# A change to a kernel

A Trainium2 kernel in raw Bass. Each change is traced through the code before it is run; then its result is given, and at the end why.

## The inputs

The reference program's inputs, by name, type and shape:

~~~text
x: float32 [2, 1024, 256]
ctx_1024: float32 [2, 64, 256]
mask_BxSxS2_bk1: bool [2, 1024, 64]
L0_attn_w_q: float32 [16, 256, 64]
L0_attn_w_k: float32 [16, 256, 64]
L0_attn_w_v: float32 [16, 256, 64]
L0_attn_w_o: float32 [1024, 256]
L0_xattn_W_kv: float32 [256, 512]
L0_xattn_b_kv: float32 [512]
L0_xattn_W_q: float32 [256, 256]
L0_xattn_b_q: float32 [256]
L0_xattn_W1: float32 [256, 1024]
L0_xattn_b1: float32 [1024]
L0_xattn_W2: float32 [1024, 256]
L0_xattn_b2: float32 [256]
L0_ffn_Wr: float32 [256, 8]
L0_ffn_br: float32 [8]
L0_ffn_W1: float32 [8, 256, 1024]
L0_ffn_b1: float32 [8, 1024]
L0_ffn_W2: float32 [8, 1024, 256]
L0_ffn_b2: float32 [8, 256]
L1_attn_W_qkv: float32 [256, 768]
L1_attn_b_qkv: float32 [768]
L1_attn_W_proj: float32 [256, 256]
L1_attn_b_proj: float32 [256]
L1_xattn_wq: float32 [256, 256]
L1_xattn_wk: float32 [256, 256]
L1_xattn_wv: float32 [256, 256]
L1_xattn_wo: float32 [256, 256]
L1_ffn_clip_x: float32 [1]
L1_ffn_clip_down: float32 [1]
L1_ffn_w_gate: float32 [704, 256]
L1_ffn_w_up: float32 [704, 256]
L1_ffn_w_down: float32 [256, 704]
~~~

## The kernel

This version passes the check below. Parts that the changes do not touch are left out, as marked.

~~~python
from contextlib import ExitStack
import concourse.bass as bass
from concourse import mybir
F32 = mybir.dt.float32
FR = mybir.dt.float32r
BF = mybir.dt.bfloat16
U8 = mybir.dt.uint8
I32 = mybir.dt.int32
ALU = mybir.AluOpType
ACT = mybir.ActivationFunctionType
AX = mybir.AxisListType
B, S, D, T = 2, 1024, 256, 2048
NT = T // 128
EPS = 1e-5
class Token:
    def __init__(self, lane):
        self.lane, self.wanted, self.value = lane, False, None
class Lane:
    def __init__(self, name, sem):
        self.name, self.sem, self.items = name, sem, []
    def do(self, fn, *need):
        t = Token(self)
        for n in need:
            if n is not None:
                n.wanted = True
        self.items.append((fn, [n for n in need if n is not None], t))
        return t
    def number(self):
        v = 0
        for _, _, t in self.items:
            if isinstance(t, DmaToken):
                continue
            if t.wanted:
                v += 1
                t.value = v
# ... lines 36 to 53 left out
    def __init__(self, sem, value):
        self.sem, self.value, self.wanted = sem, value, True
class DmaSems:
    def __init__(self, sems):
        self.sems, self.n, self.last = sems, 0, [None] * len(sems)
    def start(self, lane, out, in_, *need):
        k = self.n % len(self.sems)
        t = DmaToken(self.sems[k], 16 * (self.n // len(self.sems) + 1))
        need = [x for x in need if x is not None]
        if self.last[k] is not None:
            need.append(self.last[k])
        for x in need:
            x.wanted = True
        lane.items.append((lambda e: e.dma_start(out, in_), need, t))
        self.last[k] = t
        self.n += 1
        return t
def program(nc, A, out, upto=99):
    ctx = ExitStack()
    with ctx:
        def sem(name):
            return ctx.enter_context(nc.semaphore(name))
        PE, AC, VE, GP, SP = (Lane(n, sem(f"done_{n}")) for n in ("pe", "act", "dve", "pool", "sp"))
# ... lines 77 to 79 left out
        def sb(c, name, shape, dt=F32):
            return c.enter_context(nc.sbuf_tensor(name, shape, dt))
        PS = ctx.enter_context(nc.psum_tensor("PS", [128, 8, 512], F32))
        def mm(o, l, r, start, stop, *need, shared=False):
            return PE.do(lambda e: e.matmul(o, l, r, start=start, stop=stop, skip_group_check=shared), *need)
        def mm3(o, l, r, lo, first, last, *need, shared=False):
            (lh, ll), (rh, rl) = l, r
            mm(o, lh, rh, first, False, *need, shared=shared)
            mm(o, ll, rh, False, False, shared=shared)
            return mm(o, lh, rl, False, last, shared=shared)
        ident = sb(ctx, "ident", [128, 128])
        identb = sb(ctx, "identb", [128, 128], BF)
        X = sb(ctx, "X", [128, NT, D])
# ... lines 93 to 103 left out
        C_BK, C_BQ, C_B1, C_MB1, C_LQ, C_LK = 0, 2, 4, 12, 76, 80
        def turn(xh, xl, tile0, n, bank, tX, tfree, col0=None):
            done = []
            col0 = tile0 * 128 if col0 is None else col0
            freed = [None, None]
            for i in range(0, n, 2):
                bk = bank[(i // 2) % 2]
                fr = freed[(i // 2) % 2]
                for j in range(2):
                    for k in range(2):
                        src = X[:, tile0 + i + j, k * 128:(k + 1) * 128]
                        dst = PS[:, bk, k * 256 + j * 128:k * 256 + (j + 1) * 128]
                        t = PE.do(lambda e, dst=dst, src=src: e.transpose(dst, src, ident[:, :]),
                                  tX[i + j], t_ident, fr, tfree)
                c = col0 + i * 128
                ps = PS[:, bk, :].rearrange("p (k n) -> p k n", k=2)
                h, lo = xh[:, :, c:c + 256], xl[:, :, c:c + 256]
                a = AC.do(lambda e, h=h, ps=ps: e.activation(h, ps, ACT.Copy), t, tfree)
                v = VE.do(lambda e, h=h, lo=lo, ps=ps: e.tensor_tensor(lo, ps, h.bitcast(F32), ALU.subtract), a)
                freed[(i // 2) % 2] = v
                done += [v, v]
            return done
# ... lines 126 to 130 left out
            def chain(fn):
                def step():
                    c["t"] = VE.do(fn, c["t"])
                return step
            def stats(j, t):
                def step():
                    c["t"] = VE.do(lambda e: e.bn_stats(st_s[:, j, :], X[:, j, :]), t)
                return step
            def aggr(j):
                def step():
                    c["a"] = VE.do(lambda e: e.bn_aggr(st_a[:, j, :], st_s[:, j, :]), c["t"])
                    if j == hi - 1:
                        c["t"] = c["a"]
                return step
            def apply(j):
                def step():
                    res[j] = VE.do(lambda e: e.tensor_scalar(
                        X[:, j, :], X[:, j, :], st_a[:, j, 0:1], st_r[:, 0, j:j + 1], ALU.subtract, ALU.mult), c["t"])
                return step
# ... lines 150 to 158 left out
        def norm(tiles, tY):
            res = {}
            for step in norm_steps(tiles, tY, res):
                step()
            return [res[j] for j in tiles]
        def split(hi, lo, raw, *need):
            a = GP.do(lambda e: e.tensor_copy(hi, raw), *need)
            return GP.do(lambda e: e.tensor_tensor(lo, raw, hi.bitcast(F32), ALU.subtract), a)
        def split_v(hi, lo, raw, *need):
            a = VE.do(lambda e: e.tensor_copy(hi, raw), *need)
            return VE.do(lambda e: e.tensor_tensor(lo, raw, hi.bitcast(F32), ALU.subtract), a)
        tX = [t_x[j // 4] for j in range(NT)]
        def l0_attention(tX):
            c = ExitStack()
            xh, xl = sb(c, "a_xh", [128, 2, S], FR), sb(c, "a_xl", [128, 2, S], FR)
            V = sb(c, "a_V", [128, 8, 1024])
            Z = sb(c, "a_Z", [128, 8, S])
            QS = [[sb(c, f"a_QS{i}{j}", [128, S], FR) for j in range(2)] for i in range(2)]
            KH = [[sb(c, f"a_KH{i}{j}", [128, S], FR) for j in range(2)] for i in range(2)]
            KL = [[sb(c, f"a_KL{i}{j}", [128, S], FR) for j in range(2)] for i in range(2)]
            P = [sb(c, f"a_P{i}", [128, S]) for i in range(3)]
            PT = [sb(c, f"a_PT{i}", [128, 8, 512]) for i in range(2)]
# ... lines 181 to 192 left out
            SB = [0, 2]
            TB = 4
            ZB = 6
            wfree, wr_free = [None], [None]
            def weights(src, split=split):
                r = ld.start(SP, wr[:, :], src, wr_free[0])
                s = split(wh[:, :], wl[:, :], wr[:, :], r, wfree[0])
                wr_free[0] = s
                return s
            xfree = vfree = zfree = pfree = yfree = None
            outX = list(tX)
            for b in range(B):
# ... lines 205 to 229 left out
                def proj(p, u, w, PB, free):
# ... lines 231 to 238 left out
                    R = [slice(0, 64), slice(64, 128)]
# ... lines 240 to 353 left out
        tX = l0_attention(tX)
# ... lines 355 to 358 left out
        xh, xl = sb(ctx, "xh", [128, 2, T], FR), sb(ctx, "xl", [128, 2, T], FR)
        def add_row(tX, r, *need):
            return [GP.do(lambda e, j=j: e.tensor_tensor(X[:, j, :], X[:, j, :], rows[:, r, :], ALU.add),
                          tX[j], t_rows, *need) for j in range(NT)]
        def turned(tX, free):
            return turn(xh, xl, 0, NT, [6, 7], tX, free)
        early = ctx
# ... lines 366 to 372 left out
        def l1_prepare(old):
            ready1["wp"] = ld.start(SP, s_wp[:, :, :], A["s_wp"].rearrange("(g p) n -> p g n", p=128), old)
            ready1["bm"] = ld.start(SP, s_bm[:, :], A["s_bm"], old)
            r = ld.start(SP, s_wr[:, :], A["s_wv"], old)
            ready1["wv"] = t = split(s_vh[:, :], s_vl[:, :], s_wr[:, :], r, old)
            r = ld.start(SP, s_wr[:, :], A["s_wqk"][0], t)
            ready1["w"] = t = split(s_wh[:, :], s_wl[:, :], s_wr[:, :], r, old)
            ready1["next"] = ld.start(SP, s_wr[:, :], A["s_wqk"][1], t)
            z0 = GP.do(lambda e: e.memset(s_V1[:, :, :, 16:32], 0.0), old)
            ready1["V"] = GP.do(lambda e: e.memset(s_V1[:, :, :, 16:17], 1.0), z0)
        def l0_rest(tX):
            cm = ExitStack()
# ... lines 385 to 401 left out
            E = s_V1[:, 0:2, :, :].rearrange("p a h n -> p (a h n)").rearrange("p (j n) -> p j n", n=64)
            sm = sb(c, "c_sm", [128, 3, NT])
            kp = "(k p) n -> p k n"
            old = tX[-1]
            d = lambda o, i: ld.start(SP, o, i, old)
            t_wq = d(wq[:, :, :], A["c_wq"].rearrange(kp, p=128))
            t_wkv = d(wkv[:, :, :], A["c_wkv"].rearrange(kp, p=128))
            t_ct = d(ct[:, :, :], A["ctxT"].rearrange(kp, p=128))
            t_wr = d(wr[:, :, :], A["m_wr"].rearrange(kp, p=128))
            t_b2 = d(b2[:, :], A["m_b2"])
            s_wq = split_v(wqh[:, :, :], wql[:, :, :], wq[:, :, :], t_wq, old)
            s_wr = split_v(wrh[:, :, :], wrl[:, :, :], wr[:, :, :], t_wr, old)
            rawfree = [None, None]
            def load(W, w1, w2, used):
                a = ld.start(SP, raw1[:, :, :], w1.rearrange(kp, p=128), old, rawfree[0])
                b = ld.start(SP, raw2[:, :, :], w2.rearrange(kp, p=128), old, rawfree[1])
                rawfree[0] = split(W["w1h"][:, :, :], W["w1l"][:, :, :], raw1[:, :, :], a, old, used)
                rawfree[1] = split(W["w2h"][:, :, :], W["w2l"][:, :, :], raw2[:, :, :], b, old, used)
                return rawfree[1]
            ready = {-1: load(Ws[0], A["c_w1"], A["c_w2"], None)}
            tx = turned(tX, old)
            xb = add_row(tx, 1)
            ready[0] = load(Ws[1], A["m_w1"][0], A["m_w2"][0], None)
            for m in range(2):
                for k in range(2):
                    t = mm(PS[:, 0, m * 128:(m + 1) * 128], wkv[:, k, m * 128:(m + 1) * 128], ct[:, k, :],
                           k == 0, k == 1, t_wkv, t_ct, old)
            for m in range(2):
                tk = AC.do(lambda e, m=m: e.activation(kT[:, m, :], PS[:, 0, m * 128:(m + 1) * 128], ACT.Identity,
                                                       bias=cols[:, C_BK + m:C_BK + m + 1]), t, t_cols, old)
            for b in range(B):
# ... lines 433 to 435 left out
            for b in range(B):
                tv = VE.do(lambda e, b=b: e.tensor_tensor(v[:, b, :], PS[0:64, 1, b * 256:(b + 1) * 256],
                                                          rows[0:64, 0, :], ALU.add), t, t_rows, old)
            n, fr, tq = 0, {2: None, 3: None, 4: None}, {}
            for g in range(4):
                for m in range(2):
# ... lines 442 to 444 left out
                    for k in range(2):
                        t = mm3(PS[:, bk, :], (wqh[:, k, ms], wql[:, k, ms]), (xh[:, k, cs], xl[:, k, cs]), None,
                                k == 0, k == 1, s_wq, tx[4 * g + 3], fr[bk])
                    fr[bk] = AC.do(lambda e, m=m, cs=cs, bk=bk: e.activation(
                        qT[:, m, cs], PS[:, bk, :], ACT.Identity, bias=cols[:, C_BQ + m:C_BQ + m + 1]), t, t_cols)
                tq[g] = fr[bk]
            ta = {}
            for b in range(B):
                for j in range(8):
                    jj = 8 * b + j
                    for k in range(2):
                        t = mm(PS[:, 5, j * 64:(j + 1) * 64], qT[:, k, jj * 128:(jj + 1) * 128],
                               kT[:, k, b * 64:(b + 1) * 64], k == 0, k == 1, tq[jj // 4], tk,
                               ta.get("d0") if b else None)
                ps = PS[:, 5, :].rearrange("p (j n) -> p j n", j=8)
# ... lines 460 to 499 left out
            S_ = lambda i, h: sc[:, i, 8 * h:8 * h + 8]
            MX, LO, DM, TM, FL, SU, GG, DH = range(8)
# ... lines 502 to 515 left out
                def total(tau):
                    v(lambda e: e.tensor_tensor(dd, l, bc(tau), ALU.subtract))
                    v(lambda e: e.scalar_tensor_tensor(dd, dd, 0.0, dd, ALU.max, ALU.mult))
                    v(lambda e: e.tensor_reduce(s_(SU), dd, AX.X, ALU.add))
# ... lines 520 to 533 left out
            def turn_pair(j):
                for i in range(2):
                    for k in range(2):
                        t = PE.do(lambda e, i=i, k=k: e.transpose(
                            PS[:, 7, k * 256 + i * 128:k * 256 + (i + 1) * 128], X[:, j + i, k * 128:(k + 1) * 128],
                            ident[:, :]), tX[j + i], b7[0])
                cs = slice(j * 128, (j + 2) * 128)
                ps = PS[:, 7, :].rearrange("p (k n) -> p k n", k=2)
                a = AC.do(lambda e: e.activation(xh[:, :, cs], ps, ACT.Copy), t)
                b7[0] = VE.do(lambda e: e.tensor_tensor(xl[:, :, cs], ps, xh[:, :, cs].bitcast(F32), ALU.subtract), a)
                return b7[0]
            def norm_group(g):
                tX[4 * g:4 * g + 4] = norm(list(range(4 * g, 4 * g + 4)), [res[j] for j in range(4 * g, 4 * g + 4)])
            def turn_half(g, i):
                t = turn_pair(4 * g + 2 * i)
                for j in (4 * g + 2 * i, 4 * g + 2 * i + 1):
                    res[j] = tx[j] = t
                if i:
                    tin.update({(e, g): [t] for e in range(8)})
            def logits(g):
                for j in range(4 * g, 4 * g + 4):
                    for k in range(2):
                        cs = slice(j * 128, j * 128 + 128)
                        t = mm3(PS[:, 7, (j % 4) * 8:(j % 4) * 8 + 8], (xh[:, k, cs], xl[:, k, cs]),
                                (wrh[:, k, :], wrl[:, k, :]), None, k == 0, k == 1, tx[j], s_wr, b7[0])
                br = rows[:, 4, 0:8].unsqueeze(1).to_broadcast([128, 4, 8])
                tL0[g] = b7[0] = VE.do(lambda e: e.tensor_tensor(
                    L[:, 4 * g:4 * g + 4, :], PS[:, 7, 0:32].rearrange("p (j n) -> p j n", n=8), br, ALU.add), t)
            def gates_turn(g):
                for q in range(4):
                    t = PE.do(lambda e, q=q: e.transpose(PS[0:8, 7, q * 128:(q + 1) * 128], G[:, 4 * g + q, :],
                                                         ident[:, :]), tG[g // 2], b7[0])
                tb2[g] = b7[0] = AC.do(lambda e: e.activation(gT[:, g * 512:(g + 1) * 512], PS[0:8, 7, :], ACT.Copy), t)
            def gated_bias(g, i):
                j = 4 * g + 2 * i
                for q in range(2):
                    t = mm(PS[:, 7, q * 256:(q + 1) * 256], gT[:, (j + q) * 128:(j + q + 1) * 128], b2[:, :], True, True,
                           tb2[g], t_b2, b7[0])
                b7[0] = VE.do(lambda e: e.tensor_tensor(
                    X[:, j:j + 2, :], PS[:, 7, :].rearrange("p (q n) -> p q n", q=2), X[:, j:j + 2, :], ALU.add),
                    t, res[j], res[j + 1])
                res[j] = res[j + 1] = b7[0]
# ... lines 576 to 589 left out
            def pump(k):
                for _ in range(k):
                    if pumps:
                        h, fn = pumps.pop(0)
                        if h != state["h"]:
                            state["h"], state["t"] = h, tL0[2 * h + 1]
                        state["t"] = VE.do(fn, state["t"], tL0[2 * h])
                        if not pumps or pumps[0][0] != h:
                            tG[h] = state["t"]
            def start_pumps(h):
                pumps.extend((h, fn) for fn in entmax(h))
# ... lines 601 to 608 left out
            def next_weights(e):
                ready[e + 2] = load(Ws[(e + 1) % 2], A["m_w1"][e + 2], A["m_w2"][e + 2], used[e])
# ... lines 611 to 678 left out
        MAGIC = 12582912.0
        IR = [128] * 5 + [64]
        f_w = [sb(ctx, "f_w0", [128, 6, D])]
        f_ws = sb(ctx, "f_ws", [128, 3, 14])
        f_q, f_loads = [None] * 14, {}
        def f_load(i, old):
            d = lambda o, i_: ld.start(SP, o, i_, old)
            if i < 2:
                n = ("f_wg", "f_wu")[i]
                a = d(f_w[i][:, 0:5, :], A[n][0:640, :].rearrange("(a p) n -> p a n", p=128))
                b = d(f_w[i][0:64, 5, :], A[n][640:704, :])
                f_loads.update({6 * i + r: a if r < 5 else b for r in range(6)})
            else:
                a = d(f_w[2][:, :, :], A["f_wd"].rearrange("(a p) n -> p a n", p=128))
                f_loads.update({12: a, 13: a})
        def f_round_steps(ks, eng, old):
            steps, c = [], {}
            for k in ks:
                i, r = divmod(k, 6)
                n = IR[r] if k < 12 else 128
                ap = f_w[i][0:n, r, :]
                mx, sc, iv = (f_ws[0:n, q, k:k + 1] for q in range(3))
                def a(ap=ap, mx=mx, k=k):
                    c["t"] = VE.do(lambda e: e.tensor_reduce(mx, ap, AX.X, ALU.max, apply_absolute_value=True),
                                   old, f_loads[k])
                def b(mx=mx, sc=sc):
                    c["t"] = VE.do(lambda e: e.tensor_scalar(sc, mx, 1.0 / 127.0, None, ALU.mult), c["t"])
                def d(sc=sc, iv=iv):
                    c["t"] = VE.do(lambda e: e.reciprocal(iv, sc), c["t"])
                def g(ap=ap, iv=iv, k=k):
                    t = eng.do(lambda e: e.tensor_scalar(ap, ap, iv, 127.0, ALU.mult, ALU.min), c["t"])
                    f_q[k] = eng.do(lambda e: e.tensor_scalar(ap, ap, -128.0, MAGIC, ALU.max, ALU.add), t)
                steps += [a, b, d, g]
            return steps
        def l1_attention(tX, tx):
            c = ExitStack()
            wr, wh, wl, wp, Bm, V1 = s_wr, s_wh, s_wl, s_wp, s_bm, s_V1
            TQK = [[[sb(c, f"s_T{i}{q}{h}", [128, S], FR) for h in range(2)] for q in range(2)] for i in range(2)]
            R = 4
# ... lines 718 to 720 left out
            P = [sb(c, f"s_P{i}", [128, S]) for i in range(3)]
# ... lines 722 to 729 left out
            def weights(g):
                t = split(wh[:, :], wl[:, :], wr[:, :], loaded[0], wfree[0])
                loaded[0] = ld.start(SP, wr[:, :], A["s_wqk"][(g + 1) % 4], t)
                return t
            xb = add_row(tx, 3)
            NB, TBK, ZB, MB = [0, 1], [2, 4], 6, 7
            bfree = {0: tX[11], 1: tX[11], 2: old, 4: old, 6: old, 7: old}
            wvh, wvl = (x[:, :].rearrange("p (k n) -> p k n", k=2) for x in (s_vh, s_vl))
            def values(b, kt, bk, free):
                cs = slice(b * S + kt * 128, b * S + kt * 128 + 128)
                for k in range(2):
                    t = mm3(PS[:, bk, 0:256], (xh[:, k, cs], xl[:, k, cs]), (wvh[:, k, :], wvl[:, k, :]), None,
                            k == 0, k == 1, ready1["wv"], bfree[bk], tx[8 * b + 7])
                bfree[bk] = VE.do(lambda e, kt=kt, bk=bk: e.tensor_tensor(
                    V1[:, kt, :, 0:16], PS[:, bk, 0:256].rearrange("p (h n) -> p h n", h=16),
                    rows[:, 2, :].rearrange("p (h n) -> p h n", h=16), ALU.add), t, free, z1)
                return bfree[bk]
# ... lines 747 to 766 left out
            def gather(h):
                g, j = h // 4, h % 4
                rs = slice(32 * j, 32 * j + 32)
                i = h % R
                res = []
                for qd in range(4):
                    q, k = TQK[g % 2][0][qd // 2], TQK[g % 2][1][qd % 2]
                    ds = slice(32 * qd, 32 * qd + 32)
                    for o, s_ in ((Qs[i], q), (Ks[i], k)):
                        res.append(mv.start(SP, o[ds, :].bitcast(F32), s_[rs, :].bitcast(F32), tstage[g], qfree.get(h - R)))
                tbuf[g % 2] = (tbuf[g % 2] if j else []) + res
                return res
# ... lines 779 to 781 left out
            NH = 32
# ... lines 783 to 792 left out
            def sums(b, g, bk):
                for j in range(8):
                    t = mm(PS[:, bk, 4 * j:4 * j + 4], Zs[b][:, g, j * 128:(j + 1) * 128], Bm[:, 16:128:32], True, True,
                           t_bm, bfree[bk], zdone[16 * b + 4 * g + 3])
                r = rc[:, ng[0] % 2, :]
                bfree[bk] = zn[(b, g)] = VE.do(lambda e: e.reciprocal(r, PS[:, bk, 0:32]), t, tsp.get(1))
                ng[0] += 1
            def spread(b, g, bk):
                i = ng[0] - 1
                for half in range(2):
                    r = rc[:, i % 2, 16 * half:16 * half + 16]
                    tsp[half] = AC.do(lambda e, half=half, r=r: e.activation(
                        rx[half][:, :].rearrange("p (h n) -> p h n", n=32),
                        r.unsqueeze(2).to_broadcast([128, 16, 32]), ACT.Copy), zn[(b, g)], rexp.get(half))
            def scale(b, g, half, bk):
                for j in range(4):
                    t = mm(PS[:, bk, j * 128:(j + 1) * 128], rx[half][:, j * 128:(j + 1) * 128], ident[:, :],
                           True, True, tsp[half], bfree[bk])
                rexp[half] = t
                z = Zs[b][:, g, half * 512:half * 512 + 512]
                bfree[bk] = zdone[("n", b)] = VE.do(lambda e: e.tensor_tensor(z, z, PS[:, bk, :], ALU.mult), t)
            def project(b, j, bk):
                jj = 8 * b + j
                for g in range(4):
                    t = mm(PS[:, bk, 0:256], Zs[b][:, g, j * 128:(j + 1) * 128], wp[:, g, :], g == 0, g == 3,
                           zdone[("n", b)], t_wp, bfree[bk])
                bfree[bk] = outX[jj] = VE.do(lambda e: e.tensor_tensor(X[:, jj, :], PS[:, bk, 0:256], X[:, jj, :],
                                                                       ALU.add), t, xb[jj])
            def norm4(j, bk):
                slow.extend(norm_steps(list(range(j, j + 4)), outX[j:j + 4], outX))
            def finish(b, g):
                pieces.extend([(sums, b, g), (spread, b, g), (scale, b, g, 0), (scale, b, g, 1)])
                if g == 3:
                    for q in range(2):
                        pieces.extend([(project, b, j) for j in range(4 * q, 4 * q + 4)])
                        pieces.append((norm4, 8 * b + 4 * q))
            def pv(h, kt):
# ... lines 830 to 833 left out
                if kt == 7:
# ... lines 835 to 839 left out
                    tz[h] = a
                    zdone[h] = a
            LAG_M, LAG_S, LAG_P = 9, 13, 15
            for x in range(8 * NH + LAG_P):
                n, i = divmod(x, 8)
                def natural(half, x=x, n=n, i=i):
                    z = 2 * x + half
                    t = mm(PS[:, half, :], Qs[n % R][:, i * 128:(i + 1) * 128],
                           Ks[n % R][:, half * 512:half * 512 + 512], True, True, tN.get(z - 2), bfree[half],
                           *got[n])
                    tN[z] = VE.do(lambda e: e.tensor_reduce(
                        nm2[:, n % 2, i, half:half + 1], PS[:, half, :], AX.X, ALU.max, negate=True), t,
                        tred.get(n - 2))
                    if z % 16 == 15:
                        tred[n] = VE.do(lambda e: e.tensor_reduce(nm[:, n % 2, :], nm2[:, n % 2, :, :], AX.X,
                                                                  ALU.min), tN[z], tnm.get(n - 2))
                if x == 8:
                    f_load(0, old)
                if x == 40:
                    slow.extend(f_round_steps(range(6), GP, old))
                if n < NH:
                    if i == 0 and n % 4 == 0 and n // 4 + 1 < 8:
                        wn = weights(n // 4 + 1)
                    natural(0)
                h, i = divmod(x - LAG_M, 8)
                if i == 0 and 0 <= h < NH:
                    t = PE.do(lambda e, h=h: e.transpose(PS[0:8, MB, 0:128], nm[:, h % 2, :], ident[:, :]),
                              tred[h], bfree[MB])
                    tnm[h] = t
# ... lines 869 to 874 left out
                    trow[h] = [mv.start(SP, q[r:r + 1, :].bitcast(F32), m_[:, h % 2, :].bitcast(F32), v,
                                        tN[16 * h + 15]) for r, m_ in ((16, mh), (80, ml))]
                w_ = x - LAG_S
                if 0 <= w_ < 8 * NH:
                    h, kt = divmod(w_, 8)
                    bk = TBK[w_ % 2]
                    for half in range(2):
                        t = mm(PS[:, bk + half, :], Ks[h % R][:, kt * 128:(kt + 1) * 128],
                               Qs[h % R][:, half * 512:half * 512 + 512], True, True, tE.get((divmod(w_ - 2, 8))),
                               bfree[bk], *trow[h])
                    tE[(h, kt)] = AC.do(lambda e, bk=bk, w_=w_: e.activation(
                        P[w_ % 3][:, :].rearrange("p (a n) -> p a n", a=2), PS[:, bk:bk + 2, :], ACT.Exp, scale=0.25),
                        t, tPV.get(divmod(w_ - 3, 8)), old)
                    if kt == 7:
                        qfree[h] = t
                        if h + R < NH:
                            got[h + R] = gather(h + R)
                if x < 8 * NH:
                    natural(1)
                y = x - LAG_P
                if 0 <= y < 8 * NH:
                    pv(*divmod(y, 8))
                    if y // 8 == 15:
# ... lines 898 to 903 left out
                for _ in range(2):
                    if slow:
                        slow.pop(0)()
                n, i = divmod(x, 8)
                if i in (2, 6) and n % 4 < 2 and n // 4 + 1 < 8:
                    t = proj(n // 4 + 1, 2 * (n % 4) + (i == 6), wn)
                    if n % 4 == 1 and i == 6:
                        wfree[0] = t
            bfree[ZB] = zdone[2 * 16 - 1]
            for i, p in enumerate(pieces):
                p[0](*p[1:], (MB, ZB)[i % 2])
                while slow:
                    slow.pop(0)()
            c.close()
            return outX
        def l1_cross(tX):
            c = ExitStack()
            raw = {n: sb(c, f"x_{n}", [128, 2, D]) for n in ("wq", "wk", "wv", "wo")}
            wqh, wql = sb(c, "x_wqh", [128, 2, D], FR), sb(c, "x_wql", [128, 2, D], FR)
            ct = sb(c, "x_ct", [128, 2, 128])
            kT = sb(c, "x_kT", [128, 2, 128])
            hm = sb(c, "x_hm", [128, 8])
            Kh = [[sb(c, f"x_Kh{b}{m}", [128, 512], FR) for m in range(2)] for b in range(2)]
            Kl = [[sb(c, f"x_Kl{b}{m}", [128, 512], FR) for m in range(2)] for b in range(2)]
            Vb = [sb(c, f"x_V{b}", [128, 8, 32]) for b in range(2)]
            mk = sb(c, "x_mk", [128, NT, 64], U8)
            cap = sb(c, "x_cap", [128, NT, 64])
            qh, ql = xh, xl
            NE = 6
            E = [sb(c, f"x_E{i}", [128, 1024]) for i in range(NE)]
            Kf = E[0][:, 0:512].rearrange("p (h n) -> p h n", n=64)
            PT = [sb(c, f"x_PT{i}", [128, 8, 512]) for i in range(2)]
            sm = sb(c, "x_sm", [128, 3, 16])
            rd = sb(c, "x_rd", [128, 2, 3, 16])
            zT = [s_V1[:, 2 * i:2 * i + 2, :, :].rearrange("p a h n -> p a (h n)") for i in range(2)]
            old = tX[-1]
            kp = "(k p) n -> p k n"
            d = lambda o, i: ld.start(SP, o, i, old)
            tw = {n: d(raw[n][:, :, :], A[f"x_{n}"].rearrange(kp, p=128)) for n in raw}
            t_ct = d(ct[:, :, :], A["ctxT"].rearrange(kp, p=128))
            t_hm = d(hm[:, :], A["x_hm"])
            t_mk = d(mk[:, :, :], A["x_mask"].rearrange("(j p) n -> p j n", p=128))
            s_wq = split(wqh[:, :, :], wql[:, :, :], raw["wq"][:, :, :], tw["wq"], old)
            a = GP.do(lambda e: e.tensor_scalar(cap[:, :, :], mk[:, :, :], 0.0, 3e38, ALU.is_equal, ALU.mult), t_mk, old)
            t_cap = GP.do(lambda e: e.tensor_scalar(cap[:, :, :], cap[:, :, :], -1e10, None, ALU.add), a)
            tx = turned(tX, old)
            for m in range(2):
                for k in range(2):
                    t = mm(PS[:, 0, m * 128:(m + 1) * 128], raw["wk"][:, k, m * 128:(m + 1) * 128], ct[:, k, :],
                           k == 0, k == 1, tw["wk"], t_ct, old)
            tk = VE.do(lambda e: e.tensor_copy(kT[:, :, :], PS[:, 0, 0:256].rearrange("p (m n) -> p m n", m=2)), t, old)
            for b in range(B):
                for m in range(2):
                    a = VE.do(lambda e, b=b, m=m: e.tensor_tensor(
                        Kf[:, :, :], kT[:, m, b * 64:(b + 1) * 64].unsqueeze(1).to_broadcast([128, 8, 64]),
                        hm[:, :].unsqueeze(2).to_broadcast([128, 8, 64]), ALU.mult), tk, t_hm, old)
                    tk = split_v(Kh[b][m][:, :], Kl[b][m][:, :], E[0][:, 0:512], a)
            tv = old
            f = old
            for b in range(B):
                a = VE.do(lambda e, b=b: e.memset(Vb[b][:, :, :], 0.0), old)
                for r in range(2):
                    for k in range(2):
                        t = mm(PS[64 * r:64 * r + 64, 1, 0:256], ct[:, k, b * 64:(b + 1) * 64], raw["wv"][:, k, :],
                               k == 0, k == 1, tw["wv"], t_ct, f)
                for r in range(2):
# ... lines 970 to 972 left out
            tv = f
            fr, tq = {}, {}
            for g in range(4):
                cs = slice(g * 512, g * 512 + 512)
                bks = [4 + 2 * (g % 2) + m for m in range(2)]
                for m, bk in enumerate(bks):
                    ms = slice(m * 128, m * 128 + 128)
                    for k in range(2):
                        t = mm3(PS[:, bk, :], (wqh[:, k, ms], wql[:, k, ms]), (xh[:, k, cs], xl[:, k, cs]), None,
                                k == 0, k == 1, s_wq, tx[4 * g + 3], fr.get(bk))
                for m, bk in enumerate(bks):
                    a = AC.do(lambda e, m=m, cs=cs, bk=bk: e.activation(
                        qh[:, m, cs], PS[:, bk, :], ACT.Copy, scale=0.25), t)
                    fr[bk] = VE.do(lambda e, m=m, cs=cs, bk=bk: e.scalar_tensor_tensor(
                        ql[:, m, cs], PS[:, bk, :], 0.25, qh[:, m, cs].bitcast(F32), ALU.mult, ALU.subtract), a)
                tq[g] = fr[bks[1]]
            fw = {2: old, 3: old}
            def f_turn(n, bk, free):
                i, r = divmod(n, 6)
                w = IR[r]
                for k in range(2):
                    if i < 2:
# ... lines 995 to 1011 left out
            f_load(2, old)
            sfree = {0: f, 1: fw[3]}
            tf = {4: fr[4], 5: fr[5]}
            bo = [fr[6], fr[7]]
            tT, ex, tPVz, res, o_r, tsub, tev, tn, tzT = {}, {}, {}, {}, {}, {}, {}, {}, {}
            def scores(j):
                b = j // 8
                s0 = 2 * (j % 2)
                cs = slice(j * 128, j * 128 + 128)
                for m in range(2):
                    t = mm3(PS[:, s0 + m, :], (qh[:, m, cs], ql[:, m, cs]), (Kh[b][m][:, :], Kl[b][m][:, :]), None,
                            True, True, tq[j // 4], tk, sfree[j % 2])
                e3 = E[j % NE][:, :].rearrange("p (h n) -> p h n", h=16)
                ps = PS[:, s0:s0 + 2, :].rearrange("p a (h n) -> p (a h) n", n=64)
                cp = cap[:, j, :].unsqueeze(1).to_broadcast([128, 16, 64])
                sfree[j % 2] = VE.do(lambda e: e.tensor_tensor(e3, ps, cp, ALU.min), t, t_cap, tT.get(j - NE))
                t = VE.do(lambda e: e.tensor_reduce(sm[:, j % 3, :], e3, AX.X, ALU.max), sfree[j % 2], tsub.get(j - 3))
                mx = sm[:, j % 3, :].unsqueeze(2).to_broadcast([128, 16, 64])
                tsub[j] = GP.do(lambda e: e.tensor_tensor(e3, e3, mx, ALU.subtract), t)
            def exps(j):
                ex[j] = AC.do(lambda e: e.activation(E[j % NE][:, :], E[j % NE][:, :], ACT.Exp), tsub[j])
            def normalize(j):
                e3 = E[j % NE][:, :].rearrange("p (h n) -> p h n", h=16)
                rb = rd[:, 1, j % 3, :].unsqueeze(2).to_broadcast([128, 16, 64])
                t = VE.do(lambda e: e.tensor_reduce(rd[:, 0, j % 3, :], e3, AX.X, ALU.add), ex[j], tn.get(j - 3))
                t = VE.do(lambda e: e.reciprocal(rd[:, 1, j % 3, :], rd[:, 0, j % 3, :]), t)
                tn[j] = (GP if j % 2 else VE).do(lambda e: e.tensor_tensor(e3, e3, rb, ALU.mult), t)
            def transposes(j):
                g, q = divmod(j, 4)
                for p in range(8):
                    t = PE.do(lambda e, p=p: e.transpose(PS[:, 4 + p // 4, (p % 4) * 128:(p % 4 + 1) * 128],
                                                         E[j % NE][:, p * 128:(p + 1) * 128], ident[:, :]),
                              tn[j], tf[4 + p // 4])
                    if p % 4 == 3:
                        tf[4 + p // 4] = AC.do(lambda e, k=p // 4: e.activation(
                            PT[g % 2][:, 4 * k:4 * k + 4, q * 128:q * 128 + 128],
                            PS[:, 4 + k, :].rearrange("p (a n) -> p a n", a=4), ACT.Copy), t, tPVz.get(g - 2))
                tT[j] = t
                tev[j] = tf[5]
            def weigh(j):
                if j % 4 != 3:
                    return
                g = j // 4
                for m in range(2):
                    for p in range(4):
                        t = mm(PS[32 * p:32 * p + 32, 6 + m, :], Vb[g // 2][:, 4 * m + p, :], PT[g % 2][:, 4 * m + p, :],
                               True, True, tev[j], tv, bo[m])
                    tPVz[g] = t
                    tzT[g] = AC.do(lambda e, m=m: e.activation(zT[g % 2][:, m, :], PS[:, 6 + m, :], ACT.Copy),
                                   t, o_r.get(4 * g - 5))
                    bo[m] = tzT[g]
            def project(j):
                if j % 2 == 0:
                    return
                for i in (j - 1, j):
                    bk = 6 + i % 2
                    for k in range(2):
                        t = mm(PS[:, bk, 0:256], zT[(i // 4) % 2][:, k, (i % 4) * 128:(i % 4 + 1) * 128],
                               raw["wo"][:, k, :], k == 0, k == 1, tzT[i // 4], tw["wo"], bo[i % 2])
                    o_r[i] = t
                    bo[i % 2] = res[i] = VE.do(lambda e, i=i, bk=bk: e.tensor_tensor(
                        X[:, i, :], PS[:, bk, 0:256], X[:, i, :], ALU.add), t, tx[i])
            slow, quiet, outX = [], f_round_steps(range(6, 14), VE, old), {}
            def abs_max(j):
                f_amax[j] = VE.do(lambda e: e.tensor_reduce(f_am[:, j:j + 1], X[:, j, :], AX.X, ALU.max,
                                                            apply_absolute_value=True), outX[j])
# ... lines 1078 to 1101 left out
        def l1_mlp(tX):
            c = ExitStack()
            old = tX[-1]
            wT, dT, ws, tq = f_wT, f_dT, f_ws, f_q
            sg = sb(c, "f_sg", [128, 12])
            dg = sb(c, "f_dg", [128, 2, 128])
            sd = sb(c, "f_sd", [128, D])
            cl = sb(c, "f_cl", [128, 2])
            s4 = sb(c, "f_s4", [128, 2])
            am = f_am
            s1 = sb(c, "f_s1", [128, 12])
            xq = sb(c, "f_xq", [128, 2, T], BF)
            Xr = [sb(c, f"f_Xr{i}", [128, D]) for i in range(3)]
            H = sb(c, "f_H", [128, 6, T])
# ... lines 1116 to 1120 left out
            a = AC.do(lambda e: e.activation(s4[:, :], cl[:, :], ACT.Exp, scale=-1.0), t_cl, old)
            a = VE.do(lambda e: e.tensor_scalar(s4[:, :], s4[:, :], 1.0, 127.0, ALU.add, ALU.mult), a)
            t_s4 = VE.do(lambda e: e.reciprocal(s4[:, :], s4[:, :]), a)
            t_wT, t_dT = f_turned[1], f_turned[2]
            for k in range(2):
                t = VE.do(lambda e, k=k: e.tensor_scalar(dg[:, k, :], ident[:, :], ws[:, 1, 12 + k:13 + k], None, ALU.mult),
                          tq[12 + k])
                t = mm(PS[:, 2, k * 128:(k + 1) * 128], ones[:, :], dg[:, k, :], True, True, t, old, t_ones)
            t_sd = VE.do(lambda e: e.tensor_copy(sd[:, :], PS[:, 2, 0:256]), t, old)
            def scale_of(amax, which, *need):
                o = 4 * which
                t = VE.do(lambda e: e.tensor_reduce(s1[:, o:o + 1], amax, AX.X, ALU.max), *need)
                t = GP.do(lambda e: e.partition_all_reduce(s1[:, o + 1:o + 2], s1[:, o:o + 1], 128,
                                                           bass.bass_isa.ReduceOp.max), t)
                t = VE.do(lambda e: e.tensor_tensor(s1[:, o + 2:o + 3], s1[:, o + 1:o + 2], s4[:, which:which + 1],
                                                    ALU.mult), t, t_s4)
                return VE.do(lambda e: e.reciprocal(s1[:, o + 3:o + 4], s1[:, o + 2:o + 3]), t)
            t = f_amax[NT - 1]
            t_sx = scale_of(am[:, 0:NT], 0, t)
            for r in range(12):
                w = IR[r % 6]
                t_sg = VE.do(lambda e, r=r, w=w: e.tensor_scalar(sg[0:w, r:r + 1], ws[0:w, 1, r:r + 1], s1[0:w, 2:3], None,
                                                                 ALU.mult), t_sx, tq[r])
            xf, xr = {3: t, 4: t}, {}
            f3 = {3: old, 4: old}
            tx = []
            for j in range(NT):
                r = j % 3
                t = VE.do(lambda e, j=j, r=r: e.tensor_scalar(Xr[r][:, :], X[:, j, :], s1[:, 3:4], 127.0, ALU.mult, ALU.min),
                          t_sx, xr.get(j - 3))
                t = VE.do(lambda e, r=r: e.tensor_scalar(Xr[r][:, :], Xr[r][:, :], -128.0, MAGIC, ALU.max, ALU.add), t)
                bk = 3 + (j // 2) % 2
                for k in range(2):
# ... lines 1154 to 1157 left out
                if j % 2:
                    f3[bk] = AC.do(lambda e, j=j, bk=bk: e.activation(
                        xq[:, :, (j - 1) * 128:(j + 1) * 128], PS[:, bk, :].rearrange("p (k n) -> p k n", k=2), ACT.Copy,
                        bias=-MAGIC), u)
                    tx += [f3[bk], f3[bk]]
            n = 0
            ts, tH = {}, {}
            t_am = VE.do(lambda e: e.memset(am[:, 16:40], 0.0), t_sx)
            def maximum(n):
                g, r = divmod(n, 6)
                w, cs = IR[r], slice(g * 512, g * 512 + 512)
                return VE.do(lambda e: e.tensor_reduce(am[0:w, 16 + n:17 + n], H[0:w, r, cs], AX.X, ALU.max,
                                                       apply_absolute_value=True), tH[n], t_am)
            gf = {0: old, 1: t_sd, 2: t_sd, 3: f3[3], 4: f3[4], 5: old, 6: old, 7: old}
            for g in range(4):
                for r in range(6):
                    w = IR[r]
                    cs = slice(g * 512, g * 512 + 512)
                    b0 = 2 * (n % 4)
# ... lines 1177 to 1188 left out
                    else:
                        t = AC.do(lambda e, up=up, h=h, scale=scale: e.activation(h, up, ACT.Copy, scale=scale), t)
                        gf[b0] = gf[b0 + 1] = t
                        tH[n] = GP.do(lambda e, n=n, w=w, h=h: e.tensor_tensor(h, h, sil[n % 2][0:w, :], ALU.mult), t)
                    if n:
                        maximum(n - 1)
# ... lines 1195 to 1198 left out
            for g in range(4):
                for r in (0, 2, 3, 4, 5, 1):
                    w, cs = IR[r], slice(g * 512, g * 512 + 512)
                    eng = GP if r == 1 else VE
                    t = eng.do(lambda e, w=w, r=r, cs=cs: e.tensor_scalar(H[0:w, r, cs], H[0:w, r, cs], s1[0:w, 7:8], 127.0,
                                                                         ALU.mult, ALU.min), t_sh)
                    t = eng.do(lambda e, w=w, r=r, cs=cs: e.tensor_scalar(H[0:w, r, cs], H[0:w, r, cs], -128.0, MAGIC,
                                                                         ALU.max, ALU.add), t)
                    th[g] = AC.do(lambda e, w=w, r=r, cs=cs: e.activation(Hq[0:w, r, cs], H[0:w, r, cs], ACT.Copy,
                                                                          bias=-MAGIC), t)
            t_sdh = VE.do(lambda e: e.tensor_scalar(sd[:, :], sd[:, :], s1[:, 6:7], None, ALU.mult), t_sh, t_sd)
            outX = []
            res, yf, yr = {}, {0: gf[0], 1: gf[2], 2: gf[4], 3: gf[6]}, {}
            for j in range(NT):
                bk = 2 * (j % 4)
                for r in range(6):
                    w = IR[r]
                    t = mm(PS[:, bk, 0:256], Hq[0:w, r, j * 128:(j + 1) * 128], dT[0:w, r, :], r == 0, r == 5,
                           th[j // 4], t_dT, yf[j % 4])
                yf[j % 4] = VE.do(lambda e, j=j, bk=bk: e.tensor_tensor(yt[j % 2][:, :], PS[:, bk, 0:256], sd[:, :],
                                                                       ALU.mult), t, t_sdh)
                res[j] = VE.do(lambda e, j=j: e.tensor_tensor(X[:, j, :], X[:, j, :], yt[j % 2][:, :], ALU.add), yf[j % 4])
                if j % 4 == 3:
                    outX += norm(list(range(j - 3, j + 1)), [res[i] for i in range(j - 3, j + 1)])
            c.close()
            return outX
        if upto >= 3:
            tX = l1_attention(tX, tx)
        f_w += [sb(ctx, "f_w1", [128, 6, D]), sb(ctx, "f_wd", [128, 2, 704])]
        f_wT = [sb(ctx, f"f_wT{i}", [128, 2, 704], BF) for i in range(2)]
        f_dT = sb(ctx, "f_dT", [128, 6, D], BF)
        f_am = sb(ctx, "f_am", [128, 40])
        f_turned, f_amax = {}, {}
        if upto >= 4:
            tX = l1_cross(tX)
        if upto >= 5:
            tX = l1_mlp(tX)
        ov = out.rearrange("(t p) d -> p t d", p=128)
        last = [st.start(SP, ov[:, 4 * g:4 * g + 4, :], X[:, 4 * g:4 * g + 4, :], *tX[4 * g:4 * g + 4]) for g in range(4)]
        for lane in (PE, AC, VE, GP, SP):
            lane.number()
        block = ctx.enter_context(nc.Block())
        @block.tensor
        def _(e):
            PE.play(e)
        @block.scalar
        def _(e):
            AC.play(e)
        @block.vector
        def _(e):
            VE.play(e)
        @block.gpsimd
        def _(e):
            GP.play(e)
        @block.sync
        def _(e):
            SP.play(e)
            for t in last:
                e.wait_ge(t.sem, t.value)
def layouts(i):
# ... lines 1259 to 1262 left out
    def rows(w):
        return w.reshape(2, 128, -1).transpose(1, 0, 2).reshape(128, -1)
# ... lines 1265 to 1285 left out
    W = i["L1_attn_W_qkv"]
    def spread(w):
        return np.concatenate([w.reshape(-1, 16, 16), np.zeros((w.shape[0], 16, 16), np.float32)], axis=2).reshape(-1, 512)
# ... lines 1289 to 1302 left out
def kernel(**inputs):
# ... lines 1304 to 1309 left out
    for name, a in layouts({k: _np.asarray(v) for k, v in inputs.items()}).items():
        a = _np.ascontiguousarray(a)
        arrays[f"in_{name}"] = a
        args[name] = nc.dram_tensor(f"in_{name}", a.shape, _mybir.dt.from_np(a.dtype), kind="ExternalInput").ap()
    out = nc.dram_tensor("out_0", (T, D), _mybir.dt.float32, kind="ExternalOutput").ap()
# ... lines 1315 to 1318 left out
~~~

## The check

Each version is built for the chip and then run in the instruction-level simulator with its race detector on. The run must end, and the outputs must be finite and agree with the reference within bounds. A version can fail by a data race, a semaphore race, a deadlock, NaN or inf, wrong values, a read of memory that it has not written, or a refusal by the build. The simulator fills memory that was never written with NaN and refuses most reads of bytes that still belong to an earlier tile.

## Change 1, to the kernel above

~~~diff
--- before.py
+++ after.py
@@ -855,8 +855,9 @@
                                                                   ALU.min), tN[z], tnm.get(n - 2))
                 if x == 8:
                     f_load(0, old)
+                    t_ws = GP.do(lambda e: e.memset(f_ws[:, :, :], 0.0), old)
                 if x == 40:
-                    slow.extend(f_round_steps(range(6), GP, old))
+                    slow.extend(f_round_steps(range(6), GP, t_ws))
                 if n < NH:
                     if i == 0 and n % 4 == 0 and n // 4 + 1 < 8:
                         wn = weights(n // 4 + 1)
@@ -910,13 +911,14 @@
                     if n % 4 == 1 and i == 6:
                         wfree[0] = t
             bfree[ZB] = zdone[2 * 16 - 1]
+            tx = turn(xh, xl, 0, 8, [0, 1], [outX[j] for j in range(8)], tN[16 * NH - 1])
             for i, p in enumerate(pieces):
                 p[0](*p[1:], (MB, ZB)[i % 2])
                 while slow:
                     slow.pop(0)()
             c.close()
-            return outX
-        def l1_cross(tX):
+            return outX, tx
+        def l1_cross(tX, tx):
             c = ExitStack()
             raw = {n: sb(c, f"x_{n}", [128, 2, D]) for n in ("wq", "wk", "wv", "wo")}
             wqh, wql = sb(c, "x_wqh", [128, 2, D], FR), sb(c, "x_wql", [128, 2, D], FR)
@@ -944,20 +946,22 @@
             t_hm = d(hm[:, :], A["x_hm"])
             t_mk = d(mk[:, :, :], A["x_mask"].rearrange("(j p) n -> p j n", p=128))
             s_wq = split(wqh[:, :, :], wql[:, :, :], raw["wq"][:, :, :], tw["wq"], old)
-            a = GP.do(lambda e: e.tensor_scalar(cap[:, :, :], mk[:, :, :], 0.0, 3e38, ALU.is_equal, ALU.mult), t_mk, old)
-            t_cap = GP.do(lambda e: e.tensor_scalar(cap[:, :, :], cap[:, :, :], -1e10, None, ALU.add), a)
-            tx = turned(tX, old)
+            tx = tx + turn(xh, xl, 8, 8, [6, 7], tX[8:16], None)
             for m in range(2):
                 for k in range(2):
                     t = mm(PS[:, 0, m * 128:(m + 1) * 128], raw["wk"][:, k, m * 128:(m + 1) * 128], ct[:, k, :],
                            k == 0, k == 1, tw["wk"], t_ct, old)
             tk = VE.do(lambda e: e.tensor_copy(kT[:, :, :], PS[:, 0, 0:256].rearrange("p (m n) -> p m n", m=2)), t, old)
+            tk = [tk, tk]
             for b in range(B):
                 for m in range(2):
-                    a = VE.do(lambda e, b=b, m=m: e.tensor_tensor(
+                    a = GP.do(lambda e, b=b, m=m: e.tensor_tensor(
                         Kf[:, :, :], kT[:, m, b * 64:(b + 1) * 64].unsqueeze(1).to_broadcast([128, 8, 64]),
-                        hm[:, :].unsqueeze(2).to_broadcast([128, 8, 64]), ALU.mult), tk, t_hm, old)
-                    tk = split_v(Kh[b][m][:, :], Kl[b][m][:, :], E[0][:, 0:512], a)
+                        hm[:, :].unsqueeze(2).to_broadcast([128, 8, 64]), ALU.mult), tk[0], tk[b], t_hm, old)
+                    tk[b] = split(Kh[b][m][:, :], Kl[b][m][:, :], E[0][:, 0:512], a)
+                if b == 0:
+                    a = GP.do(lambda e: e.tensor_scalar(cap[:, :, :], mk[:, :, :], 0.0, 3e38, ALU.is_equal, ALU.mult), t_mk, old)
+                    t_cap = GP.do(lambda e: e.tensor_scalar(cap[:, :, :], cap[:, :, :], -1e10, None, ALU.add), a)
             tv = old
             f = old
             for b in range(B):
@@ -1020,11 +1024,11 @@
                 cs = slice(j * 128, j * 128 + 128)
                 for m in range(2):
                     t = mm3(PS[:, s0 + m, :], (qh[:, m, cs], ql[:, m, cs]), (Kh[b][m][:, :], Kl[b][m][:, :]), None,
-                            True, True, tq[j // 4], tk, sfree[j % 2])
+                            True, True, tq[j // 4], tk[b], sfree[j % 2])
                 e3 = E[j % NE][:, :].rearrange("p (h n) -> p h n", h=16)
                 ps = PS[:, s0:s0 + 2, :].rearrange("p a (h n) -> p (a h) n", n=64)
                 cp = cap[:, j, :].unsqueeze(1).to_broadcast([128, 16, 64])
-                sfree[j % 2] = VE.do(lambda e: e.tensor_tensor(e3, ps, cp, ALU.min), t, t_cap, tT.get(j - NE))
+                sfree[j % 2] = VE.do(lambda e: e.tensor_tensor(e3, ps, cp, ALU.min), t, t_cap, tk[1], tT.get(j - NE))
                 t = VE.do(lambda e: e.tensor_reduce(sm[:, j % 3, :], e3, AX.X, ALU.max), sfree[j % 2], tsub.get(j - 3))
                 mx = sm[:, j % 3, :].unsqueeze(2).to_broadcast([128, 16, 64])
                 tsub[j] = GP.do(lambda e: e.tensor_tensor(e3, e3, mx, ALU.subtract), t)
@@ -1137,10 +1141,7 @@
                 return VE.do(lambda e: e.reciprocal(s1[:, o + 3:o + 4], s1[:, o + 2:o + 3]), t)
             t = f_amax[NT - 1]
             t_sx = scale_of(am[:, 0:NT], 0, t)
-            for r in range(12):
-                w = IR[r % 6]
-                t_sg = VE.do(lambda e, r=r, w=w: e.tensor_scalar(sg[0:w, r:r + 1], ws[0:w, 1, r:r + 1], s1[0:w, 2:3], None,
-                                                                 ALU.mult), t_sx, tq[r])
+            t_sg = VE.do(lambda e: e.tensor_scalar(sg[:, :], ws[:, 1, 0:12], s1[:, 2:3], None, ALU.mult), t_sx, *tq[0:12])
             xf, xr = {3: t, 4: t}, {}
             f3 = {3: old, 4: old}
             tx = []
@@ -1223,14 +1224,14 @@
             c.close()
             return outX
         if upto >= 3:
-            tX = l1_attention(tX, tx)
+            tX, tx = l1_attention(tX, tx)
         f_w += [sb(ctx, "f_w1", [128, 6, D]), sb(ctx, "f_wd", [128, 2, 704])]
         f_wT = [sb(ctx, f"f_wT{i}", [128, 2, 704], BF) for i in range(2)]
         f_dT = sb(ctx, "f_dT", [128, 6, D], BF)
         f_am = sb(ctx, "f_am", [128, 40])
         f_turned, f_amax = {}, {}
         if upto >= 4:
-            tX = l1_cross(tX)
+            tX = l1_cross(tX, tx)
         if upto >= 5:
             tX = l1_mlp(tX)
         ov = out.rearrange("(t p) d -> p t d", p=128)
~~~

### Trace

1. Hunks in order.
 - x == 8: a GP memset of all `f_ws` [128,3,14], token `t_ws`. At x == 40 the round steps take `t_ws` instead of `old`.
 - After the main loop: `turn` of tiles 0-7 through PSUM banks 0 and 1, freed by `tN[16 * NH - 1]`. `l1_attention` now also returns `tx`.
 - `l1_cross`: the turn covers tiles 8-15 only, through banks 6 and 7, with `tfree` None in place of `old`.
 - Kf and its split move from VE to GP. `tk` becomes a list per batch. `cap` is built on GP after batch 0.
 - `scores` waits on `tk[b]`, and its VE min also waits on `tk[1]`.
 - `sg` is computed by one instruction over [128,12] instead of twelve narrower ones.
 - The call sites pass `tx` along.

2. `f_ws` and `sg`. Is any lane of `ws[:, 1, 0:12]` unwritten when the wide read comes? Step `b` writes `sc` on `f_ws[0:n, 1, k]`, with n = 64 for k = 5 and 11, so partitions 64-127 of those columns come only from the memset. The memset covers all 42 columns after `old`. Could it land after a round step? Steps for k = 0..5 have `a` waiting on `t_ws`; steps for k = 6..13 sit later on VE, whose queue is strict FIFO per the Trainium skill's page on TensorE, so they start after a VE instruction that already waited on `t_ws`. `s1[:, 2:3]` is written on 128 partitions by `scale_of`. The new instruction waits on `*tq[0:12]`, all filled by then. The extra lanes hold 0 times a finite scale.

3. First turn, banks 0 and 1. `natural` runs while n < 32 for natural(0) and x < 256 for natural(1); the last z is 2*255+1 = 511, and 16*32-1 = 511, so the key exists. `tN[511]` is the VE reduce that reads bank 1; `tN[510]`, reading bank 0, is before it on VE. Transposes wait on it. Printed users of other banks in the tail are 2-5, ZB 6 and MB 7. Banks 0 and 1 are free on the printed lines; the bank that `proj` uses is left out.

4. First turn, xh and xl columns 0-1023. Earlier readers are PE matmuls in `values` and `proj`. ACT writes xh after `t`, the last transpose of the pair, and the PSUM page says matmuls start and complete in program order, so those readers are finished. VE writes xl after `a`, which is after `t`.

5. Are `outX[0..7]` the normalised tokens at that point? `norm4` for batch 0 is queued by `finish(0, 3)` and pieces are popped inside the loop on lines left out (898-903). This cannot be settled from the printed lines; no verdict rests on it.

6. Bank 0 again in `l1_cross`: the wk matmul waits on `old` = `tX[-1]`, the norm of tile 15. That VE instruction is emitted in the pieces loop, after the turn's VE subtracts, and each subtract waits for its ACT read. The reuse of banks 0 and 1 is ordered.

7. Second turn: `turn(xh, xl, 8, 8, [6, 7], tX[8:16], None)`. Trip i = 0: bk = 6, `fr` = None, `tfree` = None. The needs of the transposes are `tX[8]`, then `tX[9]`, and `t_ident`. Trip i = 2: bk = 7, `tX[10]`, `tX[11]`. Trips i = 4 and 6 have `freed`. The question is who last read banks 6 and 7, and whether those tokens come after those reads.

8. The end of `l1_attention`. `finish(1, 3)` queues sums, spread, two scales, project(1,0..3), norm4(8), project(1,4..7), norm4(12). Head 31 finishes at y = 255, x = 270, the loop's last trip, so this tail falls to the closing loop, which runs `p[0](*p[1:], (MB, ZB)[i % 2])` and then empties `slow`. The applies of tiles 8-11, which give `tX[8]` to `tX[11]`, are therefore emitted on VE before project(1,4) exists.

9. Banks for the last projects. Adjacent pieces alternate 7 and 6, so project(1,6) and project(1,7) hold one of the two banks each. Each ends with `bfree[bk] = outX[jj] = VE.do(... X[:, jj, :], PS[:, bk, 0:256] ...)`, a VE read of its bank. These are VE instructions behind the applies of tiles 8-11.

10. Run PE from there. project(1,6) waits on `bfree` from project(1,4); project(1,7) waits on that from project(1,5). The next PE instruction is the transpose of tile 8 into bank 6, as norm4(12) uses only VE in its printed steps and `turn` is the first PE work in `l1_cross`. Its waits, `tX[8]` and `t_ident`, were met before: VE had passed the applies of tiles 8-11 before it did project(1,4)'s add, which project(1,6) waited for. Nothing makes PE wait for VE's add of project(1,6) or project(1,7). Those adds also wait for their own matmuls, so they are only starting while PE goes on.

11. Does `tX[12..15]` close it? Those are needed first at i = 4, after banks 6 and 7 have both been written. Formerly `turned(tX, old)` passed `old`, the tile 15 token, which follows both adds. That wait has gone with `None`. The bytes overlap too: the add reads columns 0:256 of the bank and the first transpose writes `PS[:, 6, 0:128]`. The PSUM page states that a TensorE write against a VectorE read of one bank and quadrant collides and is not arbitrated.

12. The rest. Kf on GP: for b = 0 it waits on the kT copy, and each later build waits for the previous split through `tk[0]` or `tk[b]`, so E[0] is not overwritten early. Operands are all in SBUF. `cap` is ready through `t_cap`, and the min that writes E[0] waits on `tk[1]`. `scores` takes `tk[b]` after both m. These close.

13. Weighing. The new GP and `sg` work is ordered. The dropped `tfree` leaves PE writes into banks 6 and 7 unordered with the VE reads of the last two projects, on every run as far as ordering is concerned. The race detector should report this PSUM conflict first.

Verdict before the run: it fails with a data race (chance of passing: 6 in 100).

### Result

The version failed with a data race.

~~~text
PsumBankConflict: PSUM bank conflict (core 0): DVE READ(PS) and the earlier PE WRITE(PS) both use PSUM bank 6, partitions 0-31, and nothing orders them: the earlier instruction is PE instruction #13124 and engine DVE is only synchronized with PE instructions through #13116.
Prior Instruction I-15994 :  PE Matmult out=[dt.float32@PS_set+3456:[[4096, 128], [1, 128]]] in=[dt.float32@ident_set:[[128, 128], [1, 128]], dt.float32@X_set+2432:[[4096, 128], [1, 128]]] start_tensor_calc=True stop_tensor_calc=True is_transpose=True tile_size=(128, 128) tile_position=(0, 0)  update:S[done_pe]++1
Current Instruction I-27494 : DVE TensorTensor wait:S[done_pe]>=2766 out=[dt.float32@X_set+3584:[[4096, 128], [1, 256]]] in=[dt.float32@PS_set+3072:[[4096, 128], [1, 256]], dt.float32@X_set+3584:[[4096, 128], [1, 256]]] op=AluOpType.add  update:S[done_dve]++1
~~~

## Trying a fix

Steps 10 and 11 found this. PE #13124 is tile 9's last transpose (`X_set+2432`, `PS_set+3456`) in bank 6; DVE's add for tile 14 (`X_set+3584`), `project(1, 6)`, reads that bank, synchronized only through #13116. The `None` dropped the wait; `old` follows both last adds.

~~~diff
--- before.py
+++ after.py
@@ -947,5 +947,5 @@
             t_mk = d(mk[:, :, :], A["x_mask"].rearrange("(j p) n -> p j n", p=128))
             s_wq = split(wqh[:, :, :], wql[:, :, :], raw["wq"][:, :, :], tw["wq"], old)
-            tx = tx + turn(xh, xl, 8, 8, [6, 7], tX[8:16], None)
+            tx = tx + turn(xh, xl, 8, 8, [6, 7], tX[8:16], old)
             for m in range(2):
                 for k in range(2):
~~~

Tile 15's norm token comes after both last adds on the VE queue, so banks 6 and 7 are read before the transposes write. The token is emitted earlier and needs nothing from this turn, so no cycle arises, and no tile is added. The early turn stays. What remains is a hidden second fault: left-out lines decide whether tiles 0-7 are normalised by then and whether `f` orders the query matmuls into banks 6 and 7. Both look likely, so a pass is expected. Chance of passing: 87 in 100.

The patched version passed the check.

The run confirms that `old` orders banks 6 and 7, though not on a chip. The patch cures the fault but adds more order than needed: the transposes of tiles 8-11 now also wait for tile 15's norm, which gives up their possible overlap with the last norms. Returning `bfree[MB]` and `bfree[ZB]` from `l1_attention` and waiting on them would be narrower; no run tested that. The forecast's remarks on tiles 0-7 and on `f` guessed at left-out lines.

## Why change 1 failed

The deciding rule is the PSUM page's: two engines that use one bank and quadrant must be ordered. Before the change `turned(tX, old)` held every transpose until tile 15's token, which follows both adds. A chip can be harmed: the hardware does not arbitrate, and the first and third transposes overwrite columns 0:256 that the add reads. Not run on a chip.

The trace in hindsight. The trace's verdict was right. Steps 7 to 11 decided it: the None in place of `old`, the bank alternation, and the VE adds of the last projects, which the first eight transposes do not wait for.

The recounts hold: z ends at 511, the last x is 270 with y = 255, and `f_ws` has 42 columns. `project(1, 6)` takes bank 6.

Step 5 rested on left-out lines, as did step 8's placing of `finish(1, 3)`; the result fits the latter. The patched version keeps the first turn, the `f_ws` memset, the wide `sg` and the GP Kf build, and it passed. For the check, that bears out steps 2 to 4, 6 and 12 as parts of the whole; no run tested one of these hunks alone.

To carry over. When a call that passed one late token as the free condition of PSUM banks is split or gets None, find the last use of each bank by another engine and check, bank by bank, that a wait which remains, on the first write or earlier on the writing engine, comes after that use.
